# A change to a kernel

A Trainium2 kernel in Tile. Each change is traced through the code before it is run; then its result is given, and at the end why.

## The inputs

From the reference program:

~~~python
kernel_name = 'mk_hybrid_d1_jaxref_r4_5c62de'
~~~

The reference program's inputs, by name, type and shape:

~~~text
L0_attn_a_x: float32 [4, 512, 512]
L0_attn_a_gamma: float32 [512]
L0_attn_a_beta: float32 [512]
L0_attn_a_W1: float32 [128, 512]
L0_attn_a_b1: float32 [128]
L0_attn_a_W2: float32 [64, 128]
L0_attn_a_b2: float32 [64]
L0_attn_a_W3: float32 [1, 64]
L0_attn_a_b3: float32 [1]
L0_attn_a_Wqkv: float32 [192, 512]
L0_attn_a_bqkv: float32 [192]
L0_attn_a_Wout: float32 [512, 64]
L0_attn_a_bout: float32 [512]
L0_attn_b_W_attn: float32 [512, 1536]
L0_attn_b_W_proj: float32 [512, 512]
L0_attn_b_lambda_q1: float32 [512]
L0_attn_b_lambda_k1: float32 [512]
L0_attn_b_lambda_q2: float32 [512]
L0_attn_b_lambda_k2: float32 [512]
L0_ffn_w_gate_up: float32 [4096, 512]
L0_ffn_w_down: float32 [512, 2048]
~~~

## The kernel

This version passes the check below.

~~~python
from contextlib import ExitStack
import numpy as np
import concourse.bass as bass
import concourse.tile as tile
from concourse import bass_isa, mybir
from concourse._compat import with_exitstack
from concourse.masks import make_identity
F32 = mybir.dt.float32
F16 = mybir.dt.float16
I32 = mybir.dt.int32
U32 = mybir.dt.uint32
AF = mybir.ActivationFunctionType
ALU = mybir.AluOpType
AX = mybir.AxisListType
PSUM = bass.MemoryType.PSUM
DRAM = bass.MemoryType.DRAM
RED = bass_isa.ReduceOp
B, S, D = 4, 512, 512
NT = S // 128
KK = D // 128
INTER = 2048
NC = INTER // 128
TOPK = 51
ROUNDS = (TOPK + 7) // 8
GROUPS = (13, 13, 13, 12)
EPS = 1e-5
SX = 2.0 ** 10
PK_G, PK_B, PK_B1, PK_B2, PK_W3, PK_B3, PK_M1, PK_M2, PK_N = 0, 4, 8, 9, 10, 11, 12, 13, 14
@with_exitstack
def hybrid_block(ctx: ExitStack, tc: tile.TileContext, I, out, stage=99):
    nc = tc.nc
    V, A, P, T, SP = nc.vector, nc.scalar, nc.gpsimd, nc.tensor, nc.sync
    cpool = ctx.enter_context(tc.tile_pool(name="const", bufs=1))
    big = ctx.enter_context(tc.tile_pool(name="big", bufs=6))
    sm = ctx.enter_context(tc.tile_pool(name="small", bufs=2))
    ps = ctx.enter_context(tc.tile_pool(name="ps", bufs=3, space=PSUM))
    dram = ctx.enter_context(tc.tile_pool(name="dram", bufs=1, space=DRAM))
    def const(name, shape, dt=F32):
        return cpool.tile(shape, dt, name=name, tag=name)
    def bigt(name, shape=(128, NT, D), dt=F32):
        return big.tile(list(shape), dt, name=name, tag="big")
    def zt(name):
        return ps.tile([128, 512], F32, name=name, tag="z", bufs=2)
    def acct(name):
        return ps.tile([128, 512], F32, name=name, tag="acc", bufs=4)
    def mm(o, l, r, st, sp):
        T.matmul(o, l, r, start=st, stop=sp)
    pairp = ctx.enter_context(tc.tile_pool(name="pair", bufs=3))
    wst = ctx.enter_context(tc.tile_pool(name="wst", bufs=3))
    fp = ctx.enter_context(tc.tile_pool(name="ffn", bufs=2))
    def wtmp(name):
        return pairp.tile([128, 512], F32, name=name, tag="pt", bufs=6)
    ident = const("ident", [128, 128])
    make_identity(nc, ident)
    half = const("half", [128, 8])
    P.memset(half, 0.5)
    nhalf = const("nhalf", [128, 8])
    P.memset(nhalf, -0.5)
    ebase = const("ebase", [128, 2])
    P.memset(ebase, float(np.float32(np.e)))
    ones = const("ones", [128, 32])
    P.memset(ones, 1.0)
    pk = const("pk", [128, PK_N])
    SP.dma_start(pk, I["pk"])
    w1t = const("w1t", [128, KK, 128])
    SP.dma_start(w1t, I["w1t"])
    wqkv = const("wqkv", [128, KK, 192])
    SP.dma_start(wqkv, I["wqkv"])
    bqkv = const("bqkv", [128, 192])
    SP.dma_start(bqkv, I["bqkv"].to_broadcast([128, 192]))
    wout = const("wout", [65, D])
    SP.dma_start(wout, I["wout"])
    w2t = const("w2t", [128, 64])
    SP.dma_start(w2t, I["w2t"])
    xa_d = [dram.tile([128, NT, D], F32, name=f"xa{b}", tag=f"xa{b}") for b in range(B)]
    kv_d = [dram.tile([S, 128], F32, name=f"kv{b}", tag=f"kv{b}") for b in range(B)]
    wf_d = [dram.tile([128, 2, 1536], F16, name=f"wf{c}", tag=f"wf{c}") for c in range(NC)]
    wx_d = [dram.tile([128, 2, 2, 512], F16, name=f"wx{c}", tag=f"wx{c}") for c in range(8)]
    pw = const("pw", [128, 5])
    ipw = const("ipw", [128, 5])
    sc = const("sc", [128, 16])
    s_gu, s_d, s_a, s_p, s_w = (sc[:, i : i + 1] for i in range(5))
    c_tanh, c_down, c_exp, c_proj, c_kv, w_up, w_dn = (sc[:, i : i + 1] for i in range(5, 12))
    w2s = const("w2s", [128, 2, 64], F16)
    def pow2(dst, src, n):
        P.partition_all_reduce(dst, src, 128, RED.max)
        P.tensor_tensor(dst, dst, half[:, 0:n], ALU.pow)
        V.tensor_scalar(dst, dst, 1e-18, None, ALU.max)
        V.tensor_scalar(dst.bitcast(I32), dst.bitcast(I32), 0x7F800000, None, ALU.bitwise_and)
    def prep_w2():
        j2 = sm.tile([128, 64], F32, name="j2", tag="j2", bufs=1)
        n1 = const("n1", [128, 1])
        A.activation(j2, w2t, AF.Square, accum_out=n1)
        pow2(pw[:, 4:5], n1, 1)
        V.reciprocal(ipw[:, 4:5], pw[:, 4:5])
        V.tensor_scalar(s_w, ipw[:, 4:5], 2.0 ** 12, None, ALU.mult)
        V.tensor_scalar(w_up, ipw[:, 4:5], 2.0 ** 26, None, ALU.mult)
        V.tensor_scalar(w_dn, pw[:, 4:5], 2.0 ** -26, None, ALU.mult)
        wn = sm.tile([128, 64], F32, name="w2n", tag="j2", bufs=1)
        V.tensor_scalar(wn, w2t, s_w, -1.0, ALU.mult, ALU.mult)
        V.tensor_copy(w2s[:, 0, :], wn)
        V.tensor_tensor(w2s[:, 1, :], wn, w2s[:, 0, :], ALU.subtract)
    def prep_scales():
        n2 = sm.tile([128, 68], F32, name="n2", tag="pa", bufs=1)
        loads = [I["wgu"][t * 128 : (t + 1) * 128] for t in range(32)]
        loads += [I["wdn"][t * 128 : (t + 1) * 128, q * 512 : (q + 1) * 512] for t in range(4) for q in range(4)]
        loads += [I["wat"][t * 128 : (t + 1) * 128] for t in range(12)]
        loads += [I["wpr"][t * 128 : (t + 1) * 128] for t in range(4)]
        for i, src in enumerate(loads):
            w = wtmp(f"wn{i}")
            SP.dma_start(w, src)
            A.activation(w, w, AF.Square, accum_out=n2[:, i : i + 1])
        V.tensor_reduce(n2[:, 64:68], n2[:, 32:48].rearrange("p (t q) -> p t q", q=4), AX.X, ALU.add)
        nm = const("nm", [128, 4])
        for k, (lo, hi) in enumerate(((0, 32), (64, 68), (48, 60), (60, 64))):
            V.tensor_reduce(nm[:, k : k + 1], n2[:, lo:hi], AX.X, ALU.max)
        pow2(pw[:, 0:4], nm, 4)
        V.reciprocal(ipw[:, 0:4], pw[:, 0:4])
        for k, e in enumerate((9, 12, 9, 12)):
            V.tensor_scalar(sc[:, k : k + 1], ipw[:, k : k + 1], 2.0 ** e, None, ALU.mult)
        p = [pw[:, i : i + 1] for i in range(4)]
        V.tensor_scalar(c_tanh, p[0], 2.0 ** -20, None, ALU.mult)
        V.tensor_scalar(c_down, p[0], p[0], 2.0 ** -16, ALU.mult, ALU.mult)
        V.tensor_scalar(c_down, c_down, p[1], None, ALU.mult)
        V.tensor_scalar(c_proj, p[2], p[3], 2.0 ** -21, ALU.mult, ALU.mult)
        V.tensor_scalar(c_proj, c_proj, 0.8, None, ALU.mult)
    def prep_lambda():
        dt_ = sm.tile([128, 2], F32, name="ldot", tag="ldot", bufs=1)
        for i in range(2):
            lv = [wtmp(f"lam{i}_{j}") for j in range(2)]
            for j in range(2):
                k = 2 * j + i
                SP.dma_start(lv[j], I["lam"][:, k * D : (k + 1) * D].to_broadcast([128, D]))
            V.tensor_tensor(lv[0], lv[0], lv[1], ALU.mult)
            V.tensor_reduce(dt_[:, i : i + 1], lv[0], AX.X, ALU.add)
        ev = sm.tile([128, 2], F32, name="lexp", tag="lexp", bufs=1)
        P.tensor_tensor(ev, ebase, dt_, ALU.pow)
        lm = sm.tile([128, 4], F32, name="lmv", tag="lmv", bufs=1)
        lam, nlam, mx, ic = (lm[:, i : i + 1] for i in range(4))
        V.tensor_tensor(lam, ev[:, 0:1], ev[:, 1:2], ALU.subtract)
        V.tensor_scalar(lam, lam, 0.2, None, ALU.add)
        V.tensor_scalar(nlam, lam, -1.0, None, ALU.mult)
        V.tensor_tensor(mx, lam, nlam, ALU.max)
        V.tensor_scalar(mx, mx, 1.0, None, ALU.max)
        V.reciprocal(ic, mx)
        V.scalar_tensor_tensor(c_kv, pk[:, PK_M2 : PK_M2 + 1], nlam, pk[:, PK_M1 : PK_M1 + 1], ALU.mult, ALU.add)
        V.tensor_scalar(c_kv, c_kv, ic, 2.0 ** -15, ALU.mult, ALU.mult)
        V.tensor_scalar(c_exp, pw[:, 2:3], pw[:, 2:3], 2.0 ** -12, ALU.mult, ALU.mult)
        V.tensor_scalar(c_exp, c_exp, mx, None, ALU.mult)
    def wtile(name, n):
        return wst.tile([128, n], F16, name=name, tag="wst")
    def prep_split():
        jobs = [(I["wf"][c, :, q * 512 : (q + 1) * 512], wf_d[c][:, :, q * 512 : (q + 1) * 512], s_d if q == 2 else s_gu)
                for c in range(NC) for q in range(3)]
        jobs += [(I["wx"][:, c, :], wx_d[c // 2][:, :, c % 2, :], s_a if c < 12 else s_p) for c in range(16)]
        for i, (src, dst, s) in enumerate(jobs):
            w = wtmp(f"wr{i}")
            SP.dma_start(w, src)
            o = fp.tile([128, 2, 512], F16, name=f"ws{i}", tag="fh")
            A.activation(o[:, 0, :], w, AF.Copy, scale=s)
            V.scalar_tensor_tensor(o[:, 1, :], w, s, o[:, 0, :], ALU.mult, ALU.subtract)
            SP.dma_start(dst, o)
    def layernorm(name, src, dst, scale=1.0):
        st = sm.tile([128, NT, 6], F32, name=name + "st", tag="lnst")
        mv = sm.tile([128, NT, 2], F32, name=name + "mv", tag="lnmv")
        rs = sm.tile([128, 2, NT], F32, name=name + "rs", tag="lnrs")
        for t in range(NT):
            V.bn_stats(st[:, t, :], src[:, t, :])
        for t in range(NT):
            V.bn_aggr(mv[:, t, :], st[:, t, :])
        V.tensor_scalar(rs[:, 0, :], mv[:, :, 1], EPS, scale ** -2.0, ALU.add, ALU.mult)
        P.tensor_tensor(rs[:, 1, :], rs[:, 0, :], nhalf[:, 0:NT], ALU.pow)
        for t in range(NT):
            V.tensor_scalar(dst[:, t, :], src[:, t, :], mv[:, t, 0:1], rs[:, 1, t : t + 1], ALU.subtract, ALU.mult)
    st_a = {}
    def phase_a(b):
        x = bigt(f"x{b}")
        SP.dma_start(x, I["x"][b].rearrange("(t p) d -> p t d", p=128))
        xl = bigt(f"xl{b}")
        layernorm(f"ln0_{b}", x, xl)
        V.tensor_tensor(x, x, xl, ALU.add)
        SP.dma_start(xa_d[b], x)
        layernorm(f"ln1_{b}", xl, xl)
        xn = bigt(f"xnT{b}", (128, KK, S))
        for k in range(KK):
            tp = zt(f"xt{b}_{k}")
            for t in range(NT):
                T.transpose(tp[:, t * 128 : (t + 1) * 128], xl[:, t, k * 128 : (k + 1) * 128], ident)
            A.activation(xn[:, k, :], tp, AF.Identity, scale=pk[:, PK_G + k : PK_G + k + 1], bias=pk[:, PK_B + k : PK_B + k + 1])
        hp = zt(f"hp{b}")
        for k in range(KK):
            mm(hp, w1t[:, k, :], xn[:, k, :], k == 0, k == KK - 1)
        st = sm.tile([128, 6], F32, name=f"hst{b}", tag="hst")
        mv = sm.tile([128, 2], F32, name=f"hmv{b}", tag="hmv")
        V.bn_stats(st, hp[:, 0 : S // 2])
        V.bn_aggr(mv, st)
        ht = bigt(f"ht{b}", (128, 2, 2, S))
        hc, tr = ht[:, 0], ht[:, 1]
        V.tensor_scalar(hc[:, 0, :], hp, mv[:, 0:1], None, ALU.subtract)
        V.tensor_scalar(hc[:, 1, :], hc[:, 0, :], pk[:, PK_B1 : PK_B1 + 1], None, ALU.add)
        m1 = sm.tile([128, 6], F32, name=f"hm{b}", tag="hm")
        V.tensor_reduce(m1[:, 0:1], hc.rearrange("p a n -> p (a n)"), AX.X, ALU.max, apply_absolute_value=True)
        P.partition_all_reduce(m1[:, 1:2], m1[:, 0:1], 128, RED.max)
        V.tensor_scalar(m1[:, 1:2], m1[:, 1:2], 1e-18, None, ALU.max)
        V.tensor_scalar(m1[:, 1:2].bitcast(I32), m1[:, 1:2].bitcast(I32), 0x7F800000, None, ALU.bitwise_and)
        V.reciprocal(m1[:, 2:3], m1[:, 1:2])
        V.tensor_scalar(m1[:, 3:4], m1[:, 2:3], 2.0 ** 14, None, ALU.mult)
        V.tensor_scalar(m1[:, 4:5], m1[:, 2:3], w_up, pk[:, PK_B2 : PK_B2 + 1], ALU.mult, ALU.mult)
        V.tensor_scalar(m1[:, 5:6], m1[:, 1:2], w_dn, pk[:, PK_W3 : PK_W3 + 1], ALU.mult, ALU.mult)
        V.tensor_scalar(hc, hc, m1[:, 3:4], None, ALU.mult)
        V.tensor_scalar(tr.bitcast(I32), hc.bitcast(I32), -8192, None, ALU.bitwise_and)
        hw = pairp.tile([128, 2, S], F32, name=f"hw{b}", tag="hw", bufs=2)
        hv = hw.bitcast(F16).rearrange("p a (n t) -> p a n t", t=2)
        A.copy(hv[:, :, :, 1], tr)
        V.tensor_tensor(hv[:, :, :, 0], hc, tr, ALU.subtract)
        zp = zt(f"zp{b}")
        av = hw[:, 1, :].bitcast(F16).rearrange("p (g s k t) -> p g s k t", s=2, k=16, t=2)
        for n, (w, t) in enumerate(((0, 0), (1, 1), (0, 1))):
            for s in range(2):
                mm(zp[64 * s : 64 * s + 64, 0:256], w2s[:, w, :], av[:, :, s, :, t], n == 0, n == 2)
        zb = sm.tile([128, 256], F32, name=f"zb{b}", tag="zb")
        V.tensor_scalar(zb, zp[:, 0:256], -1.0, m1[:, 4:5], ALU.mult, ALU.add)
        w3 = sm.tile([128, 47], F32, name=f"w3{b}", tag="w3")
        P.memset(w3, 0.0)
        V.tensor_copy(w3[0:64, 15:16], m1[0:64, 5:6])
        V.tensor_copy(w3[64:128, 31:32], m1[64:128, 5:6])
        q = sm.tile([128, NT, 64], F32, name=f"q{b}", tag="q")
        kv = sm.tile([128, NT, 128], F32, name=f"kvs{b}", tag="kv", bufs=1)
        for t in range(NT):
            qp = zt(f"qp{b}_{t}")
            for k in range(KK):
                mm(qp[:, 0:192], xn[:, k, t * 128 : (t + 1) * 128], wqkv[:, k, :], k == 0, k == KK - 1)
            V.tensor_tensor(q[:, t, :], qp[:, 0:64], bqkv[:, 0:64], ALU.add)
            V.tensor_tensor(kv[:, t, :], qp[:, 64:192], bqkv[:, 64:192], ALU.add)
        SP.dma_start(kv_d[b].rearrange("(t p) e -> p t e", p=128), kv)
        st_a[b] = (hw, zb, w3, q)
    sims = {}
    def pair_tile(b, it):
        free = 4 * b + it < 6
        hw, zb, w3, _ = st_a[b]
        sim = ps.tile([128, S], F32, name=f"sim{b}_{it}", tag="sim", bufs=1)
        for k in range(16):
            rr = []
            for g in range(4):
                i1 = it * 128 + g * 32 + k
                m = pairp.tile([128, 2, S], F32, name=f"m{b}_{i1}", tag="m")
                V.tensor_scalar(m[:, 0, :], hw[:, 0, :], hw[:, 1, i1 : i1 + 1], None, ALU.min)
                V.tensor_scalar(m[:, 1, :], hw[:, 0, :], hw[:, 1, i1 + 16 : i1 + 17], None, ALU.min)
                mv = m.bitcast(F16).rearrange("p a (n t) -> p a n t", t=2)
                z = zt(f"z{b}_{i1}") if free and g % 3 else ps.tile([128, S], F32, name=f"z{b}_{i1}", tag="pz", bufs=1)
                for n, (w, t) in enumerate(((0, 0), (1, 1), (0, 1))):
                    for s in range(2):
                        mm(z[64 * s : 64 * s + 64, :], w2s[:, w, :], mv[:, s, :, t], n == 0, n == 2)
                r = pairp.tile([128, S], F32, name=f"r{b}_{i1}", tag="r", bufs=6)
                c = it * 64 + g * 16 + k
                A.activation(r, z, AF.Relu, bias=zb[:, c : c + 1])
                rr.append(r)
            for g in range(4):
                mm(sim[32 * g : 32 * g + 32, :], w3[:, 15 - k : 47 - k], rr[g], k == 0, k == 15)
        s = sm.tile([128, S], F32, name=f"sims{b}_{it}", tag="sims", bufs=2)
        A.activation(s, sim, AF.Identity, bias=pk[:, PK_B3 : PK_B3 + 1])
        dg = s[:, it * 128 : (it + 1) * 128]
        P.affine_select(dg, dg, [[-1, 128]], ALU.not_equal, 0.0, base=0, channel_multiplier=1)
        sims[b, it] = s
    gp = ctx.enter_context(tc.tile_pool(name="gath", bufs=5))
    aos = {}
    def topk_tile(b, it):
        s = sims.pop((b, it))
        idx = sm.tile([128, 8 * ROUNDS], U32, name=f"idx{b}_{it}", tag="idx")
        vm = sm.tile([128, 8 * ROUNDS], F32, name=f"vm{b}_{it}", tag="vm")
        for r in range(ROUNDS):
            sl = slice(8 * r, 8 * r + 8)
            V.max(vm[:, sl], s)
            V.max_index(idx[:, sl], vm[:, sl], s)
            if r + 1 < ROUNDS:
                V.match_replace(s, vm[:, sl], s, -3.0e38)
        q = st_a[b][3][:, it, :]
        sc_ = gp.tile([128, TOPK, 32], F32, name=f"sc{b}_{it}", tag="sc", bufs=1)
        gs = []
        lo = 0
        for gi, n in enumerate(GROUPS):
            g = gp.tile([128, 13, 128], F32, name=f"g{b}_{it}_{gi}", tag="g")
            for j in range(n):
                P.indirect_dma_start(
                    g[:, j, :], None, kv_d[b], bass.IndirectOffsetOnAxis(ap=idx[:, lo + j : lo + j + 1], axis=0))
            V.tensor_tensor(g[:, :n, 0:64], g[:, :n, 0:64], q.unsqueeze(1).to_broadcast([128, n, 64]), ALU.mult)
            V.tensor_tensor(sc_[:, lo : lo + n, :], g[:, :n, 0:32], g[:, :n, 32:64], ALU.add)
            gs.append((g, lo, n))
            lo += n
        mx = sm.tile([128, 2, 32], F32, name=f"mx{b}_{it}", tag="mx")
        V.tensor_reduce(mx[:, 0, :], sc_.rearrange("p n h -> p h n"), AX.X, ALU.max)
        V.tensor_tensor(sc_, sc_, mx[:, 0, :].unsqueeze(1).to_broadcast([128, TOPK, 32]), ALU.subtract)
        A.activation(sc_, sc_, AF.Exp, scale=float(1.0 / np.sqrt(2.0)))
        V.tensor_reduce(mx[:, 1, :], sc_.rearrange("p n h -> p h n"), AX.X, ALU.add)
        V.reciprocal(mx[:, 1, :], mx[:, 1, :])
        pa = sm.tile([128, 4, 64], F32, name=f"pa{b}_{it}", tag="pa", bufs=1)
        for gi, (g, lo, n) in enumerate(gs):
            pv = g[:, :n, 64:128]
            V.tensor_tensor(
                pv.rearrange("p n (d h) -> p n d h", d=2),
                pv.rearrange("p n (d h) -> p n d h", d=2),
                sc_[:, lo : lo + n, :].unsqueeze(2).to_broadcast([128, n, 2, 32]), ALU.mult)
            V.tensor_reduce(pa[:, gi, :], pv.rearrange("p n c -> p c n"), AX.X, ALU.add)
        ao = sm.tile([128, 64], F32, name=f"ao{b}_{it}", tag="ao", bufs=8)
        V.tensor_reduce(ao, pa.rearrange("p g c -> p c g"), AX.X, ALU.add)
        V.tensor_tensor(
            ao.rearrange("p (d h) -> p d h", d=2), ao.rearrange("p (d h) -> p d h", d=2),
            mx[:, 1, :].unsqueeze(1).to_broadcast([128, 2, 32]), ALU.mult)
        aos[b, it] = ao
    def out_a(b):
        X = big.tile([128, NT, D], F32, name=f"X{b}", tag="X", bufs=2)
        SP.dma_start(X, xa_d[b])
        for it in range(NT):
            tp = zt(f"aop{b}_{it}")
            T.transpose(tp[0:64, 0:128], aos.pop((b, it)), ident)
            at = sm.tile([65, 128], F32, name=f"at{b}_{it}", tag="at")
            P.memset(at[64:65, :], 1.0)
            A.copy(at[0:64, :], tp[0:64, 0:128])
            op = zt(f"op{b}_{it}")
            mm(op, at, wout, True, True)
            V.tensor_tensor(X[:, it, :], op, X[:, it, :], ALU.add)
        return X
    def normed_t(name, X):
        xh = bigt(name + "xh")
        layernorm(name, X, xh, scale=SX)
        xt = bigt(name + "xt", (128, 2, KK, S), F16)
        for t in range(NT):
            tp = zt(f"{name}t{t}")
            for k in range(KK):
                T.transpose(tp[:, k * 128 : (k + 1) * 128], xh[:, t, k * 128 : (k + 1) * 128], ident)
            tv = tp.rearrange("p (k n) -> p k n", k=KK)
            cs = slice(t * 128, (t + 1) * 128)
            A.copy(xt[:, 0, :, cs], tv)
            V.tensor_tensor(xt[:, 1, :, cs], tv, xt[:, 0, :, cs], ALU.subtract)
        return xt
    PARTS = ((0, 0), (0, 1), (1, 0))
    def ffn(name, X):
        xt = normed_t(name, X)
        acc = [acct(f"{name}a{t}") for t in range(NT)]
        for c in range(NC):
            w = wtile(f"{name}w{c}", 3072)
            SP.dma_start(w.rearrange("p (h n) -> p h n", h=2), wf_d[c])
            wg = w.rearrange("p (h n) -> p h n", h=2)[:, :, 0:1024].rearrange("p h (g k m) -> p h g k m", g=2, k=KK)
            wd = w.rearrange("p (h n) -> p h n", h=2)[:, :, 1024:1536]
            gu = []
            for g in range(2):
                z = zt(f"{name}z{c}_{g}")
                n = 0
                for (i, j) in PARTS:
                    for k in range(KK):
                        mm(z, wg[:, i, g, k, :], xt[:, j, k, :], n == 0, n == 11)
                        n += 1
                gu.append(z)
            t = fp.tile([128, S], F32, name=f"{name}t{c}", tag="ft")
            gs = fp.tile([128, 2, S], F32, name=f"{name}g{c}", tag="fg")
            A.activation(t, gu[0], AF.Tanh, scale=c_tanh)
            A.copy(gs[:, 0, :], gu[0])
            A.activation(gs[:, 1, :], gu[1], AF.Copy, scale=2.0 ** -35)
            V.scalar_tensor_tensor(t, t, 1.0, gs[:, 0, :], ALU.add, ALU.mult)
            V.tensor_tensor(t, gs[:, 1, :], t, ALU.mult)
            h = fp.tile([128, 2, S], F16, name=f"{name}h{c}", tag="fh")
            A.copy(h[:, 0, :], t)
            V.tensor_tensor(h[:, 1, :], t, h[:, 0, :], ALU.subtract)
            for n, (i, j) in enumerate(PARTS):
                for tt in range(NT):
                    mm(acc[tt], h[:, i, tt * 128 : (tt + 1) * 128], wd[:, j, :], c == 0 and n == 0, c == NC - 1 and n == 2)
            yield
        for tt in range(NT):
            V.scalar_tensor_tensor(X[:, tt, :], acc[tt], c_down, X[:, tt, :], ALU.mult, ALU.add)
    def attn_b(name, X):
        xt = normed_t(name, X)
        qk_d = []
        for g in range(4):
            w = wtile(f"{name}wq{g}", 2048).rearrange("p (h j k m) -> p h j k m", h=2, j=2, k=KK)
            SP.dma_start(w.rearrange("p h j k m -> p h j (k m)"), wx_d[g])
            qk_d.append(dram.tile([2, 2, 128, S], F16, name=f"{name}qkd{g}", tag="qkd", bufs=8))
            for a in range(2):
                z = zt(f"{name}qk{g}_{a}")
                n = 0
                for (i, j) in PARTS:
                    for k in range(KK):
                        mm(z, w[:, i, a, k, :], xt[:, j, k, :], n == 0, n == 11)
                        n += 1
                hl = fp.tile([128, 2, S], F16, name=f"{name}hl{g}_{a}", tag="fh")
                cs = 2.0 ** -13 if a == 0 else c_kv
                A.activation(hl[:, 0, :], z, AF.Copy, scale=cs)
                V.scalar_tensor_tensor(hl[:, 1, :], z, cs, hl[:, 0, :], ALU.mult, ALU.subtract)
                SP.dma_start(qk_d[g][a].rearrange("h p n -> p h n"), hl)
            yield
        def load2(nm, c):
            ws = []
            for kp in range(2):
                w = wtile(f"{name}{nm}{kp}", 2048).rearrange("p (h j n) -> p h j n", h=2, j=2)
                SP.dma_start(w, wx_d[c + kp])
                ws.append(w)
            return ws
        def rows(z, l, ws, t):
            n = 0
            for (i, j) in PARTS:
                for k in range(KK):
                    mm(z, l[:, i, k, t * 128 : (t + 1) * 128], ws[k // 2][:, j, k % 2, :], n == 0, n == 11)
                    n += 1
        v = bigt(name + "v", (128, NT, D))
        ws = load2("wv", 4)
        for t in range(NT):
            z = zt(f"{name}v{t}")
            rows(z, xt, ws, t)
            A.copy(v[:, t, :], z)
            yield
        def stack(g):
            qks = bigt(f"{name}qks{g}", (98, 2, 4, S), F16)
            qs, ks = qks[:, 0], qks[:, 1]
            for dst, a, order in ((qs, 0, (0, 0, 1)), (ks, 1, (0, 1, 0))):
                for r, part in enumerate(order):
                    SP.dma_start(dst[32 * r : 32 * r + 32], qk_d[g][a, part].rearrange("(h r) n -> r h n", h=4))
            P.memset(ks[96:98], 2.0 ** 11)
            nm = sm.tile([128, 4, 4], F32, name=f"{name}nm{g}", tag="nm")
            for h in range(4):
                for t in range(NT):
                    z = zt(f"{name}s{g}_{h}_{t}")
                    mm(z, qs[0:96, h, t * 128 : (t + 1) * 128], ks[0:96, h, :], True, True)
                    V.tensor_reduce(nm[:, h, t : t + 1], z, AX.X, ALU.max)
                yield
            ms = sm.tile([128, 32], F32, name=f"{name}ms{g}", tag="ms")
            mh = sm.tile([128, 16], F16, name=f"{name}mh{g}", tag="mh")
            nf = nm.rearrange("p h t -> p (h t)")
            V.tensor_scalar(nf, nf, -(2.0 ** -11), None, ALU.mult)
            V.tensor_copy(mh, nf)
            V.tensor_copy(ms[:, 0:16], mh)
            V.tensor_tensor(ms[:, 16:32], nf, mh, ALU.subtract)
            zm = zt(f"{name}mt{g}")
            T.transpose(zm[0:32, 0:128], ms, ident)
            mr = sm.tile([32, 128], F16, name=f"{name}mr{g}", tag="mr")
            A.copy(mr, zm[0:32, 0:128])
            for part in range(2):
                SP.dma_start(qs[96 + part : 97 + part].rearrange("o h (t n) -> o (h t) n", n=128), mr[16 * part : 16 * part + 16, :])
            stacks.append((qs, ks))
        stacks = []
        yield from stack(0)
        at = bigt(name + "ao", (128, 2, KK, S), F16)
        for g in range(4):
            if g < 3:
                yield from stack(g + 1)
            qs, ks = stacks[g]
            av = acct(f"{name}av{g}")
            al = acct(f"{name}al{g}")
            for st in range(NT):
                pt = [wtmp(f"{name}pt{g}_{st}_{h}") for h in range(4)]
                for h in range(4):
                    z = zt(f"{name}st{g}_{st}_{h}")
                    mm(z, ks[:, h, st * 128 : (st + 1) * 128], qs[:, h, :], True, True)
                    A.activation(pt[h], z, AF.Exp, scale=c_exp)
                for h in range(4):
                    c0 = (4 * g + h) * 32
                    mm(av[32 * h : 32 * h + 32, :], v[:, st, c0 : c0 + 32], pt[h], st == 0, st == NT - 1)
                for h in range(4):
                    mm(al[32 * h : 32 * h + 32, :], ones, pt[h], st == 0, st == NT - 1)
                yield
            rl = fp.tile([128, S], F32, name=f"{name}rl{g}", tag="ft")
            V.reciprocal(rl, al)
            V.scalar_tensor_tensor(rl, av, 2.0 ** -10, rl, ALU.mult, ALU.mult)
            A.copy(at[:, 0, g, :], rl)
            V.tensor_tensor(at[:, 1, g, :], rl, at[:, 0, g, :], ALU.subtract)
            yield
        ws = load2("wp", 6)
        for t in range(NT):
            z = zt(f"{name}p{t}")
            rows(z, at, ws, t)
            V.scalar_tensor_tensor(X[:, t, :], z, c_proj, X[:, t, :], ALU.mult, ALU.add)
            yield
    def tail(b):
        X = out_a(b)
        yield
        if stage >= 2:
            yield from ffn(f"f{b}", X)
        if stage >= 3:
            yield from attn_b(f"b{b}", X)
        if stage >= 4:
            yield from ffn(f"e{b}", X)
        SP.dma_start(out[b].rearrange("(t p) d -> p t d", p=128), X)
    def run(*gens):
        gens = list(gens)
        while gens:
            gens = [g for g in gens if next(g, True) is None]
    prep_w2()
    phase_a(0)
    phase_a(1)
    for it in range(NT):
        pair_tile(0, it)
        if it:
            topk_tile(0, it - 1)
        if it == 2:
            prep_scales()
            prep_lambda()
    topk_tile(0, NT - 1)
    prep_split()
    for it in range(NT):
        pair_tile(1, it)
    for b in range(B):
        if b + 2 < B:
            phase_a(b + 2)
        run(tail(b))
        for it in range(NT):
            if b + 1 < B:
                topk_tile(b + 1, it)
            if b + 2 < B:
                pair_tile(b + 2, it)
def _layouts(v):
    f = {k[3:]: np.ascontiguousarray(np.asarray(a)) for k, a in v.items()}
    perm = np.array([2 * h + d for d in range(2) for h in range(32)])
    wqkv = f["attn_a_Wqkv"].reshape(3, 64, D)[:, perm].reshape(192, D)
    bqkv = f["attn_a_bqkv"].reshape(3, 64)[:, perm].reshape(1, 192)
    kt = lambda w: w.T.reshape(KK, 128, -1).transpose(1, 0, 2)
    m1 = np.tile(np.repeat(np.array([1.0, 0.0], np.float32), 16), 4)[:, None]
    pk = np.concatenate(
        [f["attn_a_gamma"].reshape(KK, 128).T, f["attn_a_beta"].reshape(KK, 128).T, f["attn_a_b1"][:, None],
         np.tile(f["attn_a_b2"], 2)[:, None], np.tile(f["attn_a_W3"][0], 2)[:, None],
         np.broadcast_to(f["attn_a_b3"], (128, 1)), m1, 1.0 - m1], axis=1)
    wgu, wdn = f["ffn_w_gate_up"], f["ffn_w_down"]
    g = wgu.reshape(2, NC, 128, KK, 128).transpose(1, 4, 0, 3, 2).reshape(NC, 128, 1024)
    d = wdn.T.reshape(NC, 128, D)
    wat, wpr = f["attn_b_W_attn"], f["attn_b_W_proj"]
    c = np.arange(256).reshape(4, 4, 16)
    cols = []
    for t in range(4):
        for o in (0, 256):
            cols.append(np.concatenate([np.concatenate([c[t, h] + o, c[t, h] + o + 512]) for h in range(4)]))
    wx = [wat[:, i].reshape(KK, 128, 128).transpose(1, 0, 2).reshape(128, 512) for i in cols]
    wx += [wat[k * 128 : (k + 1) * 128, 1024:] for k in range(KK)]
    wx += [wpr[k * 128 : (k + 1) * 128] for k in range(KK)]
    lam = np.concatenate([f["attn_b_lambda_" + n] for n in ("q1", "q2", "k1", "k2")])[None]
    r = {
        "x": f["attn_a_x"], "pk": pk, "w1t": kt(f["attn_a_W1"]), "wqkv": kt(wqkv), "bqkv": bqkv,
        "wout": np.concatenate([f["attn_a_Wout"][:, perm].T, f["attn_a_bout"][None]]), "w2t": f["attn_a_W2"].T,
        "wgu": wgu, "wdn": wdn, "wat": wat.T, "wpr": wpr, "wf": np.concatenate([g, d], axis=2),
        "wx": np.stack(wx, axis=1), "lam": lam,
    }
    return {k: np.ascontiguousarray(a) for k, a in r.items()}
def kernel(**inputs):
    import concourse.bacc as bacc
    from concourse.bass_utils import run_bass_kernel_spmd
    arrays = _layouts(inputs)
    nc = bacc.Bacc("TRN2", target_bir_lowering=False, num_devices=1)
    I = {k: nc.dram_tensor(k, a.shape, mybir.dt.from_np(a.dtype), kind="ExternalInput").ap() for k, a in arrays.items()}
    out = nc.dram_tensor("out", (B, S, D), F32, kind="ExternalOutput").ap()
    with tile.TileContext(nc) as tc:
        hybrid_block(tc, I, out)
    r = run_bass_kernel_spmd(nc, [arrays], core_ids=[0])
    return r.results[0]["out"]
~~~

## The check

Each version is built for the chip and then run in the instruction-level simulator with its race detector on. The run must end, and the outputs must be finite and agree with the reference within bounds. A version can fail by a data race, a semaphore race, a deadlock, NaN or inf, wrong values, a read of memory that it has not written, or a refusal by the build. The simulator fills memory that was never written with NaN and refuses most reads of bytes that still belong to an earlier tile. Tile gives a tile its slot at its first write; tiles of one tag take their slots in the order in which the code first writes them, while other ready work may be reordered; a deadlock over slots is found when the kernel is built.

## Change 1, to the kernel above

~~~diff
--- before.py
+++ after.py
@@ -31,7 +31,7 @@
     nc = tc.nc
     V, A, P, T, SP = nc.vector, nc.scalar, nc.gpsimd, nc.tensor, nc.sync
     cpool = ctx.enter_context(tc.tile_pool(name="const", bufs=1))
-    big = ctx.enter_context(tc.tile_pool(name="big", bufs=6))
+    big = ctx.enter_context(tc.tile_pool(name="big", bufs=5))
     sm = ctx.enter_context(tc.tile_pool(name="small", bufs=2))
     ps = ctx.enter_context(tc.tile_pool(name="ps", bufs=3, space=PSUM))
     dram = ctx.enter_context(tc.tile_pool(name="dram", bufs=1, space=DRAM))
@@ -46,7 +46,7 @@
     def mm(o, l, r, st, sp):
         T.matmul(o, l, r, start=st, stop=sp)
     pairp = ctx.enter_context(tc.tile_pool(name="pair", bufs=3))
-    wst = ctx.enter_context(tc.tile_pool(name="wst", bufs=3))
+    wst = ctx.enter_context(tc.tile_pool(name="wst", bufs=2))
     fp = ctx.enter_context(tc.tile_pool(name="ffn", bufs=2))
     def wtmp(name):
         return pairp.tile([128, 512], F32, name=name, tag="pt", bufs=6)
@@ -209,7 +209,7 @@
         V.tensor_scalar(m1[:, 5:6], m1[:, 1:2], w_dn, pk[:, PK_W3 : PK_W3 + 1], ALU.mult, ALU.mult)
         V.tensor_scalar(hc, hc, m1[:, 3:4], None, ALU.mult)
         V.tensor_scalar(tr.bitcast(I32), hc.bitcast(I32), -8192, None, ALU.bitwise_and)
-        hw = pairp.tile([128, 2, S], F32, name=f"hw{b}", tag="hw", bufs=2)
+        hw = pairp.tile([128, 2, S], F32, name=f"hw{b}", tag="hw", bufs=4)
         hv = hw.bitcast(F16).rearrange("p a (n t) -> p a n t", t=2)
         A.copy(hv[:, :, :, 1], tr)
         V.tensor_tensor(hv[:, :, :, 0], hc, tr, ALU.subtract)
@@ -218,13 +218,13 @@
         for n, (w, t) in enumerate(((0, 0), (1, 1), (0, 1))):
             for s in range(2):
                 mm(zp[64 * s : 64 * s + 64, 0:256], w2s[:, w, :], av[:, :, s, :, t], n == 0, n == 2)
-        zb = sm.tile([128, 256], F32, name=f"zb{b}", tag="zb")
+        zb = sm.tile([128, 256], F32, name=f"zb{b}", tag="zb", bufs=4)
         V.tensor_scalar(zb, zp[:, 0:256], -1.0, m1[:, 4:5], ALU.mult, ALU.add)
-        w3 = sm.tile([128, 47], F32, name=f"w3{b}", tag="w3")
+        w3 = sm.tile([128, 47], F32, name=f"w3{b}", tag="w3", bufs=4)
         P.memset(w3, 0.0)
         V.tensor_copy(w3[0:64, 15:16], m1[0:64, 5:6])
         V.tensor_copy(w3[64:128, 31:32], m1[64:128, 5:6])
-        q = sm.tile([128, NT, 64], F32, name=f"q{b}", tag="q")
+        q = sm.tile([128, NT, 64], F32, name=f"q{b}", tag="q", bufs=4)
         kv = sm.tile([128, NT, 128], F32, name=f"kvs{b}", tag="kv", bufs=1)
         for t in range(NT):
             qp = zt(f"qp{b}_{t}")
@@ -236,7 +236,7 @@
         st_a[b] = (hw, zb, w3, q)
     sims = {}
     def pair_tile(b, it):
-        free = 4 * b + it < 6
+        free = b == 0
         hw, zb, w3, _ = st_a[b]
         sim = ps.tile([128, S], F32, name=f"sim{b}_{it}", tag="sim", bufs=1)
         for k in range(16):
@@ -367,7 +367,7 @@
             yield
         for tt in range(NT):
             V.scalar_tensor_tensor(X[:, tt, :], acc[tt], c_down, X[:, tt, :], ALU.mult, ALU.add)
-    def attn_b(name, X):
+    def attn_b(name, X, late=False):
         xt = normed_t(name, X)
         qk_d = []
         for g in range(4):
@@ -388,17 +388,15 @@
                 SP.dma_start(qk_d[g][a].rearrange("h p n -> p h n"), hl)
             yield
         def load2(nm, c):
-            ws = []
+            w = bigt(name + nm, (128, 2, 2, 2, 512), F16)
             for kp in range(2):
-                w = wtile(f"{name}{nm}{kp}", 2048).rearrange("p (h j n) -> p h j n", h=2, j=2)
-                SP.dma_start(w, wx_d[c + kp])
-                ws.append(w)
-            return ws
-        def rows(z, l, ws, t):
+                SP.dma_start(w[:, kp], wx_d[c + kp])
+            return w
+        def rows(z, l, w, t):
             n = 0
             for (i, j) in PARTS:
                 for k in range(KK):
-                    mm(z, l[:, i, k, t * 128 : (t + 1) * 128], ws[k // 2][:, j, k % 2, :], n == 0, n == 11)
+                    mm(z, l[:, i, k, t * 128 : (t + 1) * 128], w[:, k // 2, j, k % 2, :], n == 0, n == 11)
                     n += 1
         v = bigt(name + "v", (128, NT, D))
         ws = load2("wv", 4)
@@ -442,8 +440,11 @@
             if g < 3:
                 yield from stack(g + 1)
             qs, ks = stacks[g]
-            av = acct(f"{name}av{g}")
-            al = acct(f"{name}al{g}")
+            if late:
+                av = ps.tile([128, S], F32, name=f"{name}av{g}", tag="sim", bufs=1)
+                al = ps.tile([128, S], F32, name=f"{name}al{g}", tag="pz", bufs=1)
+            else:
+                av, al = acct(f"{name}av{g}"), acct(f"{name}al{g}")
             for st in range(NT):
                 pt = [wtmp(f"{name}pt{g}_{st}_{h}") for h in range(4)]
                 for h in range(4):
@@ -468,43 +469,55 @@
             rows(z, at, ws, t)
             V.scalar_tensor_tensor(X[:, t, :], z, c_proj, X[:, t, :], ALU.mult, ALU.add)
             yield
-    def tail(b):
-        X = out_a(b)
-        yield
-        if stage >= 2:
-            yield from ffn(f"f{b}", X)
-        if stage >= 3:
-            yield from attn_b(f"b{b}", X)
-        if stage >= 4:
-            yield from ffn(f"e{b}", X)
+    def run(*gens):
+        for g in gens:
+            if len(gens) == 1:
+                for _ in g[0]:
+                    pass
+        if len(gens) > 1:
+            done = [0] * len(gens)
+            live = set(range(len(gens)))
+            while live:
+                i = min(live, key=lambda j: done[j] / gens[j][1])
+                if next(gens[i][0], True) is not None:
+                    live.discard(i)
+                done[i] += 1
+    def store(b, X):
         SP.dma_start(out[b].rearrange("(t p) d -> p t d", p=128), X)
-    def run(*gens):
-        gens = list(gens)
-        while gens:
-            gens = [g for g in gens if next(g, True) is None]
     prep_w2()
     phase_a(0)
     phase_a(1)
+    prep_scales()
     for it in range(NT):
         pair_tile(0, it)
         if it:
             topk_tile(0, it - 1)
         if it == 2:
-            prep_scales()
             prep_lambda()
     topk_tile(0, NT - 1)
     prep_split()
-    for it in range(NT):
-        pair_tile(1, it)
-    for b in range(B):
-        if b + 2 < B:
-            phase_a(b + 2)
-        run(tail(b))
+    phase_a(2)
+    phase_a(3)
+    X = {}
+    for b in range(1, B):
         for it in range(NT):
-            if b + 1 < B:
-                topk_tile(b + 1, it)
-            if b + 2 < B:
-                pair_tile(b + 2, it)
+            pair_tile(b, it)
+            if it:
+                topk_tile(b, it - 1)
+        topk_tile(b, NT - 1)
+        f = b - 1
+        X[f] = out_a(f)
+        run((ffn(f"f{f}", X[f]), 1))
+        if f < B - 2:
+            run((attn_b(f"b{f}", X[f]), 1))
+            run((ffn(f"e{f}", X[f]), 1))
+            store(f, X[f])
+    X[3] = out_a(3)
+    run((attn_b("b2", X[2], True), 45), (ffn("f3", X[3]), 16))
+    run((ffn("e2", X[2]), 16), (attn_b("b3", X[3], True), 45))
+    store(2, X[2])
+    run((ffn("e3", X[3]), 1))
+    store(3, X[3])
 def _layouts(v):
     f = {k[3:]: np.ascontiguousarray(np.asarray(a)) for k, a in v.items()}
     perm = np.array([2 * h + d for d in range(2) for h in range(32)])
@@ -543,7 +556,7 @@
     nc = bacc.Bacc("TRN2", target_bir_lowering=False, num_devices=1)
     I = {k: nc.dram_tensor(k, a.shape, mybir.dt.from_np(a.dtype), kind="ExternalInput").ap() for k, a in arrays.items()}
     out = nc.dram_tensor("out", (B, S, D), F32, kind="ExternalOutput").ap()
-    with tile.TileContext(nc) as tc:
+    with tile.TileContext(nc, schedule_with_timeline_sim=True) as tc:
         hybrid_block(tc, I, out)
     r = run_bass_kernel_spmd(nc, [arrays], core_ids=[0])
     return r.results[0]["out"]
~~~

### Trace

1. The diff in order.
 - Pool `big` goes from 6 to 5 slots and `wst` from 3 to 2.
 - `hw`, `zb`, `w3` and `q` in `phase_a` get `bufs=4`.
 - `free` becomes `b == 0`, which changes who uses the PSUM tags `z` and `pz`.
 - `attn_b` gains `late`. `load2` now fills one `big` tile of (128, 2, 2, 2, 512) F16, and `rows` indexes it.
 - With `late`, `av` takes tag `sim` and `al` takes tag `pz`.
 - `run` takes weighted pairs. `tail` is replaced by an explicit order, `prep_scales` moves up, and `phase_a(2)` and `phase_a(3)` move before batch 1's pair tiles.
 - `TileContext` receives `schedule_with_timeline_sim=True`.

2. Space per partition. A `big` slot is 4*512*4 = 8192 B, so one fewer gives -8192. The largest `wst` tile is 3072 F16 = 6144 B, so -6144. `hw` is 2*512*4 = 4096 B, two more: +8192. `zb` is 1024 B, two more: +2048. `q` is 4*64*4 = 1024 B: +2048. `w3` is 188 B, two more, under 520 B even when padded. The sum is -14336 + about 12800, which is below zero, so SBUF does not grow. The new weight tile is 2*2*2*512*2 = 8192 B and does not enlarge a `big` slot.

3. PSUM: `z` 2, `acc` 4, `sim` 1, `pz` 1 make 8 banks, the count the Trainium skill gives. The late tiles are `[128, S]` F32, 2 KiB, under existing tags with `bufs=1`, so no bank is added.

4. Does the new weight indexing fetch the same blocks? `wx_d[c]` is [128, h, j, 512]; `SP.dma_start(w[:, kp], wx_d[c + kp])` copies a [128, 2, 2, 512] block. The old read was `ws[k // 2][:, j, k % 2, :]`, the new one `w[:, k // 2, j, k % 2, :]`. For k=0: kp 0, column half 0; for k=3: kp 1, half 1. `j` selects hi or lo in both. Both halves are written before `rows` reads them, by calls earlier in `load2`. The operand is 512 contiguous F16 along one partition: the same blocks reach the matmul.

5. Does 5 `big` slots starve? In `phase_a` the live tiles are `x`, `xl`, `xnT`, `ht`: 4. For `attn_b` late beside `ffn`, `run` starts with both done counts 0, so attention goes first: `xh`, `xt(b2)`. Then the ffn has the smaller ratio and writes its `xh`, then `xt(f3)`, which lives to the ffn's end. At the v phase `wv` is first written, then `v`: live are xt(b2), xt(f3), wv, v = 4. `qks0` comes after the last `rows(z, xt, ws, t)`, so xt(b2) and wv can go.

6. Continuing: `qks1` first write: live xt(f3), v, qks0, qks1 = 4. `at` is called before the loop but first written by `A.copy(at[:, 0, g, :], rl)` at g=0's end: 5 at most. `qks2` at g=1: qks0's last reader is g=0's `mm(z, ks..., qs...)`, earlier in code, so xt(f3), v, qks1, at, qks2 = 5. `qks3` at g=2 replaces qks1: 5. `wp` follows g=3, when v, qks2 and qks3 are finished: at most at, wp, xt(f3) = 3. The slot count is met exactly, with each needed release earlier in code than the write. Slots are taken from a free pool, so the long-lived `v` does not block a fixed rotation. The pair e2 with b3 has the same shape, with xt(e2) first.

7. Can another tag be held across a yield by both generators? In `ffn`, `w`, `z`, `t`, `gs`, `h` end before `yield`; only `acc` and `xt` persist. In `attn_b`, `wq`, `pt` (4 of 6), `hl` and `rl` end within one step. The old `ws`, two `wst` tiles held across yields, is gone, so 2 `wst` slots suffice. `nm` spans yields only in attention, and one attention runs at a time. `av` and `al` span yields but sit in `sim` and `pz`, while the ffn holds all 4 `acc`. Pair tiles are all earlier in code, so they release those two tags.

8. Is `av` legal in its new bank? The four h outputs are partitions 32h..32h+31, one quadrant each, with `start` at st==0 and accumulation after. The Trainium skill's PSUM page makes groups in different quadrants independent, so one group's first matmul does not clear another's bits. `V.scalar_tensor_tensor(rl, av, ...)` has one PSUM tensor, with `rl` in SBUF. Legal.

9. Lifetimes of per-batch state. `st_a` now keeps four batches, and four slots exist for each of hw, zb, w3, q. `sims` has 2 slots: `pair_tile(b, it)` then `topk_tile(b, it-1)` leaves at most two. `ao` has 8: at b=1 batches 0 and 1 are 8 tiles, then `out_a(0)` frees 4 before batch 2's; b=3 holds batches 2 and 3. `X` has 2: X0 is stored before X1, X1 before X2, and X2, X3 coexist. All counts fit.

10. Moved `prep_scales`: it reads only inputs and `half`, and writes `n2` (tag `pa`, read out before topk's `pa`), `pw`, `ipw`, `sc`. `prep_lambda` still follows it and reads `pw[:, 2:3]`; `prep_split` reads `s_*` later. No column is read ahead of its writer.

11. Does `free = b == 0` trap `z`? For b=0, g=1 and g=2 use `z`, each released after its Relu, with `pz` for g=0 and 3. No z outlives its g step. The closing order is sound.

12. `run` by hand: a single pair iterates `g[0]` to the end. With two, a yield gives None and keeps it live; exhaustion gives True, discarded. Attention yields 4+4+4+27+5+4 = 48 against weight 45; the weight only sets the mix. Final updates of X happen inside the last `next`. Orders: f, b, e, store for 0 and 1; f2, then b2 with f3, then e2 with b3, store 2, e3, store 3. Each stage precedes its dependant.

13. The `schedule_with_timeline_sim` argument's meaning is not in the printed lines, so no fault rests on it; Tile still derives dependencies and waits.

14. Weighing: the riskiest new access is the fifth `big` slot at `qks2` beside `xt(f3)`, closed by qks0's last matmul lying before `at`'s first `A.copy`. The remaining doubt is slot policy or the new scheduling option. The forecast is that the version passes.

Verdict before the run: it passes the check (chance of passing: 85 in 100).

### Result

The version passed the check.

## Why change 1 passed

A near version deadlocked:

~~~text
DeadlockException: Deadlock detected!
Tile b2av0_25152 (needed by I-25170, InstMatmult from kernel.py::47) is waiting for a slot of tag 'acc' of pool 'ps' (bufs=4); all of that tag's slots are held by f3a0_24538, f3a1_24539, f3a2_24540, f3a3_24541.
Tile b2st0_2_0_25256 (needed by I-25257, InstMatmult from kernel.py::47) is waiting for a slot of tag 'z' of pool 'ps' (bufs=2); all of that tag's slots are held by b2st0_1_2_25238, b2st0_1_3_25241.
[cut]
~~~

From that version to this one:

~~~diff
--- before.py
+++ after.py
@@ -368,5 +368,5 @@
         for tt in range(NT):
             V.scalar_tensor_tensor(X[:, tt, :], acc[tt], c_down, X[:, tt, :], ALU.mult, ALU.add)
-    def attn_b(name, X):
+    def attn_b(name, X, late=False):
         xt = normed_t(name, X)
         qk_d = []
@@ -441,6 +441,9 @@
                 yield from stack(g + 1)
             qs, ks = stacks[g]
-            av = acct(f"{name}av{g}")
-            al = acct(f"{name}al{g}")
+            if late:
+                av = ps.tile([128, S], F32, name=f"{name}av{g}", tag="sim", bufs=1)
+                al = ps.tile([128, S], F32, name=f"{name}al{g}", tag="pz", bufs=1)
+            else:
+                av, al = acct(f"{name}av{g}"), acct(f"{name}al{g}")
             for st in range(NT):
                 pt = [wtmp(f"{name}pt{g}_{st}_{h}") for h in range(4)]
@@ -511,6 +514,6 @@
             store(f, X[f])
     X[3] = out_a(3)
-    run((attn_b("b2", X[2]), 45), (ffn("f3", X[3]), 16))
-    run((ffn("e2", X[2]), 16), (attn_b("b3", X[3]), 45))
+    run((attn_b("b2", X[2], True), 45), (ffn("f3", X[3]), 16))
+    run((ffn("e2", X[2]), 16), (attn_b("b3", X[3], True), 45))
     store(2, X[2])
     run((ffn("e3", X[3]), 1))
~~~

The place most likely to break is `av` and `al` of `attn_b` while an `ffn` is suspended beside it. `ffn` keeps its four `acct` tiles from the first chunk until the final `V.scalar_tensor_tensor(X[:, tt, :], acc[tt], ...)`, across every `yield`, and tag `acc` has `bufs=4`.

In the near version `av` also came from `acct`. The message shows the result: b2av0 waits for `acc`, whose four slots are f3a0 to f3a3. These are freed only by the end of f3, which needs `z` tiles. The two `z` slots are held by b2st0_1_2 and b2st0_1_3. Likely, as the cut message does not print it, their Exp cannot run because six `pt` slots hold the four tiles of st 0 and two of st 1, which wait for the `av` matmuls. That count matches the two tiles named.

Here `late=True` puts `av` in tag `sim` and `al` in tag `pz`. Both tags serve `pair_tile`, and every call of it lies earlier in the code, so the slots come free without f3. For batches 0 and 1 `late` stays False, and `run` takes one generator at a time, so `acc` suffices.

The deciding rule comes from the code and the message: a tile held across a yield must not need slots that its partner holds to its end, where that end itself needs slots held behind the waiting tile (here the `z` slots). The near version yields no program, so nothing reaches a chip.

The trace in hindsight. Step 7 decided it: `av` and `al` "sit in `sim` and `pz`, while the ffn holds all 4 `acc`", with the pair tiles earlier in the code.

Step 12 is false in "Final updates of X happen inside the last `next`": that holds for `ffn`, but `attn_b` yields after each update, so its last update is in the 48th `next` and the 49th only ends it. The order is unaffected. Its 48 yields recount correctly, as do the 5 `big` slots of step 6.

Step 13 rightly left the meaning of `schedule_with_timeline_sim` open, as the printed lines do not give it, and step 6 took its slots from a free pool. The pass settles that the build accepts the option and that five `big` and two `wst` slots suffice here.

To carry over. When two generators are interleaved, list the tiles each holds across a `yield` and check per tag that the partner's next first write needs none of those slots before the holder can finish.
